# First gated cross-attention: softmax-weight transposes spread over three PSUM banks, the PE and ScalarE order around them, and the slots in which the projected values are stored and reloaded

A Trainium2 kernel in raw Bass, reviewed for correctness before it was run.

## The reference

~~~python
import numpy as np
import jax
import jax.numpy as jnp
def _softmax(x, axis=-1):
    return jax.nn.softmax(x, axis=axis)
def _gelu(x):
    return jax.nn.gelu(x, approximate=True)
def _silu(x):
    return jax.nn.silu(x)
def _sigmoid(x):
    return jax.nn.sigmoid(x)
def _layernorm(x, axis=-1, eps=1e-05):
    m = jnp.mean(x, axis=axis, keepdims=True)
    v = jnp.var(x, axis=axis, keepdims=True)
    return (x - m) / jnp.sqrt(v + eps)
def _scatter_add(tgt, idx, src, axis=0):
    return tgt.at[idx].add(src)
def _segment_sum(src, seg, n):
    return jax.ops.segment_sum(src, seg, n)
kernel_name = 'mk_flamingo_gated_d2_seqx_r4_679b9d'
def setup_inputs(seed: int=0):
    np.random.seed(seed)
    _w = jnp.asarray
    def _rec_inputs():
        import jax
        import jax.numpy as jnp
        _rk = jax.random.key(seed)
        x = 7.22e-05 + 1 * jax.random.normal(jax.random.fold_in(_rk, 1), (4, 1024, 256), jnp.float32)
        _lenS = 1024 - jax.random.randint(jax.random.fold_in(_rk, 7), (4,), 0, max(1, 1024 // 4) + 1, jnp.int32)
        _lenS2 = 77 - jax.random.randint(jax.random.fold_in(_rk, 8), (4,), 0, max(1, 77 // 4) + 1, jnp.int32)
        _ctx_768P = jax.random.normal(jax.random.fold_in(_rk, 11), (4, 16, 192), jnp.float32)
        _ctx_768c = jax.random.dirichlet(jax.random.fold_in(_rk, 511), 0.3 * jnp.ones((16,), jnp.float32), (4, 77))
        _ctx_768t = jnp.einsum('bsk,bkd->bsd', _ctx_768c, _ctx_768P)
        _ctx_768t = _ctx_768t * jax.lax.rsqrt(jnp.mean(jnp.square(_ctx_768t)) + 1e-12) * 0.953939
        ctx_768 = -0.000191848 + 0.999787 * (_ctx_768t + 0.3 * jax.random.normal(jax.random.fold_in(_rk, 611), (4, 77, 192), jnp.float32))
        _g = jax.random.normal(jax.random.fold_in(_rk, 9001), (2, 2), jnp.float32)
        _g = jnp.sign(_g) * jnp.maximum(jnp.abs(_g), 1.0) + (_g == 0) * 1.0
        g_xattn = _g[0]
        g_ffn = _g[1]
        return (x, ctx_768, g_xattn, g_ffn)
    x, ctx_768, g_xattn, g_ffn = _rec_inputs()
    def _L0_xattn_setup():
        import jax, jax.numpy as jnp
        import numpy as np
        NUM_HEADS = 16
        CLAMP = 10000.0
        key = jax.random.key(seed)
        ks = jax.random.split(key, 8)
        B, Nq, Nkv, Cq, Ckv = (4, 512, 512, 256, 192)
        s_q = 1.0 / np.sqrt(Cq)
        s_kv = 1.0 / np.sqrt(Ckv)
        return {'query': jax.random.normal(ks[0], (B, Nq, Cq), jnp.float32), 'key_value': jax.random.normal(ks[1], (B, Nkv, Ckv), jnp.float32), 'Wq': jax.random.normal(ks[2], (Cq, Cq), jnp.float32) * s_q, 'bq': jnp.zeros((Cq,), jnp.float32), 'Wk': jax.random.normal(ks[3], (Ckv, Cq), jnp.float32) * s_kv, 'bk': jnp.zeros((Cq,), jnp.float32), 'Wv': jax.random.normal(ks[4], (Ckv, Cq), jnp.float32) * s_kv, 'bv': jnp.zeros((Cq,), jnp.float32), 'Wo': jax.random.normal(ks[5], (Cq, Cq), jnp.float32) * s_q, 'bo': jnp.zeros((Cq,), jnp.float32)}
    _L0_xattn_all = _L0_xattn_setup()
    _L0_xattn_in = {k: v for k, v in _L0_xattn_all.items() if k in ('Wq', 'bq', 'Wk', 'bk', 'Wv', 'bv', 'Wo', 'bo')}
    del _L0_xattn_all
    def _L0_ffn_setup():
        import jax, jax.numpy as jnp
        import numpy as np
        TOP_K = 2
        key = jax.random.key(seed)
        ks = jax.random.split(key, 6)
        B, L, D, E, F = (2, 512, 256, 8, 1024)
        x = jax.random.normal(ks[0], (B, L, D), dtype=jnp.float32)
        Wg = jax.random.normal(ks[1], (D, E), dtype=jnp.float32) * D ** (-0.5)
        W1 = jax.random.normal(ks[2], (E, D, F), dtype=jnp.float32) * D ** (-0.5)
        b1 = jnp.zeros((E, F), dtype=jnp.float32)
        W2 = jax.random.normal(ks[3], (E, F, D), dtype=jnp.float32) * F ** (-0.5)
        b2 = jnp.zeros((E, D), dtype=jnp.float32)
        return {'x': x, 'Wg': Wg, 'W1': W1, 'b1': b1, 'W2': W2, 'b2': b2}
    _L0_ffn_all = _L0_ffn_setup()
    _L0_ffn_in = {k: v for k, v in _L0_ffn_all.items() if k in ('Wg', 'W1', 'b1', 'W2', 'b2')}
    del _L0_ffn_all
    def _L1_xattn_setup():
        import jax, jax.numpy as jnp
        import numpy as np
        NUM_HEADS = 16
        HEAD_DIM = 64
        INNER = NUM_HEADS * HEAD_DIM
        QUERY_DIM = 256
        CONTEXT_DIM = 192
        SCALE = HEAD_DIM ** (-0.5)
        key = jax.random.key(seed)
        ks = jax.random.split(key, 6)
        B, NQ, NKV = (8, 256, 512)
        query = jax.random.normal(ks[0], (B, NQ, QUERY_DIM), dtype=jnp.float32)
        context = jax.random.normal(ks[1], (B, NKV, CONTEXT_DIM), dtype=jnp.float32)
        w_q = jax.random.normal(ks[2], (QUERY_DIM, INNER), dtype=jnp.float32) * QUERY_DIM ** (-0.5)
        w_kv = jax.random.normal(ks[3], (CONTEXT_DIM, 2 * INNER), dtype=jnp.float32) * CONTEXT_DIM ** (-0.5)
        w_out = jax.random.normal(ks[4], (INNER, QUERY_DIM), dtype=jnp.float32) * INNER ** (-0.5)
        b_out = jax.random.normal(ks[5], (QUERY_DIM,), dtype=jnp.float32) * 0.01
        return {'query': query, 'context': context, 'w_q': w_q, 'w_kv': w_kv, 'w_out': w_out, 'b_out': b_out}
    _L1_xattn_all = _L1_xattn_setup()
    _L1_xattn_in = {k: v for k, v in _L1_xattn_all.items() if k in ('w_q', 'w_kv', 'w_out', 'b_out')}
    del _L1_xattn_all
    def _L1_ffn_setup():
        import jax, jax.numpy as jnp
        import numpy as np
        def _ste(w, w_q):
            return w + jax.lax.stop_gradient(w_q - w)
        def quantize_w8_per(w, axis):
            amax = jnp.clip(jnp.max(jnp.abs(w), axis=axis, keepdims=True), 1e-08, None)
            scale = 127.0 / amax
            w_q = jnp.clip(jnp.round(w * scale), -128.0, 127.0) / scale
            return _ste(w, w_q)
        def quantize_a16(x):
            amax = jnp.clip(jnp.max(jnp.abs(x)), 1e-08, None)
            scale = 32767.0 / amax
            x_q = jnp.clip(jnp.round(x * scale), -32768.0, 32767.0) / scale
            return _ste(x, x_q)
        key = jax.random.key(seed)
        k1, k2, k3 = jax.random.split(key, 3)
        d_model, d_ff = (256, 1024)
        x = jax.random.normal(k1, (4, 512, d_model), dtype=jnp.float32)
        W_in = jax.random.normal(k2, (d_model, d_ff), dtype=jnp.float32) / np.sqrt(d_model)
        b_in = jnp.zeros((d_ff,), dtype=jnp.float32)
        W_out = jax.random.normal(k3, (d_ff, d_model), dtype=jnp.float32) / np.sqrt(d_ff)
        b_out = jnp.zeros((d_model,), dtype=jnp.float32)
        return {'x': x, 'W_in': W_in, 'b_in': b_in, 'W_out': W_out, 'b_out': b_out}
    _L1_ffn_all = _L1_ffn_setup()
    _L1_ffn_in = {k: v for k, v in _L1_ffn_all.items() if k in ('W_in', 'b_in', 'W_out', 'b_out')}
    del _L1_ffn_all
    return {'x': x, 'ctx_768': ctx_768, 'g_xattn': g_xattn, 'g_ffn': g_ffn, 'L0_xattn_Wq': _L0_xattn_in['Wq'], 'L0_xattn_bq': _L0_xattn_in['bq'], 'L0_xattn_Wk': _L0_xattn_in['Wk'], 'L0_xattn_bk': _L0_xattn_in['bk'], 'L0_xattn_Wv': _L0_xattn_in['Wv'], 'L0_xattn_bv': _L0_xattn_in['bv'], 'L0_xattn_Wo': _L0_xattn_in['Wo'], 'L0_xattn_bo': _L0_xattn_in['bo'], 'L0_ffn_Wg': _L0_ffn_in['Wg'], 'L0_ffn_W1': _L0_ffn_in['W1'], 'L0_ffn_b1': _L0_ffn_in['b1'], 'L0_ffn_W2': _L0_ffn_in['W2'], 'L0_ffn_b2': _L0_ffn_in['b2'], 'L1_xattn_w_q': _L1_xattn_in['w_q'], 'L1_xattn_w_kv': _L1_xattn_in['w_kv'], 'L1_xattn_w_out': _L1_xattn_in['w_out'], 'L1_xattn_b_out': _L1_xattn_in['b_out'], 'L1_ffn_W_in': _L1_ffn_in['W_in'], 'L1_ffn_b_in': _L1_ffn_in['b_in'], 'L1_ffn_W_out': _L1_ffn_in['W_out'], 'L1_ffn_b_out': _L1_ffn_in['b_out']}
def reference(x, ctx_768, g_xattn, g_ffn, L0_xattn_Wq, L0_xattn_bq, L0_xattn_Wk, L0_xattn_bk, L0_xattn_Wv, L0_xattn_bv, L0_xattn_Wo, L0_xattn_bo, L0_ffn_Wg, L0_ffn_W1, L0_ffn_b1, L0_ffn_W2, L0_ffn_b2, L1_xattn_w_q, L1_xattn_w_kv, L1_xattn_w_out, L1_xattn_b_out, L1_ffn_W_in, L1_ffn_b_in, L1_ffn_W_out, L1_ffn_b_out):
    import jax
    import jax.numpy as jnp
    def _L0_xattn_ref(query, key_value, Wq, bq, Wk, bk, Wv, bv, Wo, bo):
        import jax, jax.numpy as jnp
        import numpy as np
        NUM_HEADS = 16
        CLAMP = 10000.0
        B, Nq, Cq = query.shape
        Nkv = key_value.shape[1]
        H = NUM_HEADS
        D = Cq // H
        scale = D ** (-0.5)
        q = (query @ Wq + bq).reshape(B, Nq, H, D).transpose(0, 2, 1, 3)
        k = (key_value @ Wk + bk).reshape(B, Nkv, H, D).transpose(0, 2, 1, 3)
        v = (key_value @ Wv + bv).reshape(B, Nkv, H, D).transpose(0, 2, 1, 3)
        attn = jnp.einsum('bhqd,bhkd->bhqk', q, k) * scale
        attn = jnp.clip(attn, -CLAMP, CLAMP)
        attn = jax.nn.softmax(attn, axis=-1)
        attn = jnp.where(jnp.any(jnp.isnan(attn)), jnp.asarray(1.0 / Nkv, attn.dtype), attn)
        x = jnp.einsum('bhqk,bhkd->bqhd', attn, v).reshape(B, Nq, Cq)
        return x @ Wo + bo
    def _L0_ffn_ref(x, Wg, W1, b1, W2, b2):
        import jax, jax.numpy as jnp
        import numpy as np
        TOP_K = 2
        b, l, d = x.shape
        E = Wg.shape[1]
        xt = x.reshape(b * l, d)
        N = xt.shape[0]
        S = jax.nn.sigmoid(xt @ Wg)
        G, I = jax.lax.top_k(S, TOP_K)
        h = jax.nn.gelu(jnp.einsum('nd,edf->enf', xt, W1) + b1[:, None, :])
        y = jnp.einsum('enf,efd->end', h, W2) + b2[:, None, :]
        combine = jnp.zeros((N, E), dtype=x.dtype).at[jnp.arange(N)[:, None], I].add(G)
        out = jnp.einsum('ne,end->nd', combine, y)
        return out.reshape(b, l, d)
    def _L1_xattn_ref(query, context, w_q, w_kv, w_out, b_out):
        import jax, jax.numpy as jnp
        import numpy as np
        NUM_HEADS = 16
        HEAD_DIM = 64
        INNER = NUM_HEADS * HEAD_DIM
        QUERY_DIM = 256
        CONTEXT_DIM = 192
        SCALE = HEAD_DIM ** (-0.5)
        B, NQ, _ = query.shape
        NKV = context.shape[1]
        q = query @ w_q
        kv = context @ w_kv
        k, v = jnp.split(kv, 2, axis=-1)
        q = q.reshape(B, NQ, NUM_HEADS, HEAD_DIM).transpose(0, 2, 1, 3)
        k = k.reshape(B, NKV, NUM_HEADS, HEAD_DIM).transpose(0, 2, 1, 3)
        v = v.reshape(B, NKV, NUM_HEADS, HEAD_DIM).transpose(0, 2, 1, 3)
        scores = jnp.einsum('bhqd,bhkd->bhqk', q, k) * SCALE
        attn = jax.nn.softmax(scores, axis=-1)
        out = jnp.einsum('bhqk,bhkd->bhqd', attn, v)
        out = out.transpose(0, 2, 1, 3).reshape(B, NQ, INNER)
        return out @ w_out + b_out
    def _L1_ffn_ref(x, W_in, b_in, W_out, b_out):
        import jax, jax.numpy as jnp
        import numpy as np
        def _ste(w, w_q):
            return w + jax.lax.stop_gradient(w_q - w)
        def quantize_w8_per(w, axis):
            amax = jnp.clip(jnp.max(jnp.abs(w), axis=axis, keepdims=True), 1e-08, None)
            scale = 127.0 / amax
            w_q = jnp.clip(jnp.round(w * scale), -128.0, 127.0) / scale
            return _ste(w, w_q)
        def quantize_a16(x):
            amax = jnp.clip(jnp.max(jnp.abs(x)), 1e-08, None)
            scale = 32767.0 / amax
            x_q = jnp.clip(jnp.round(x * scale), -32768.0, 32767.0) / scale
            return _ste(x, x_q)
        W_in_sim = quantize_w8_per(W_in, axis=0)
        W_out_sim = quantize_w8_per(W_out, axis=1)
        x_sim = quantize_a16(x)
        hidden = jax.nn.gelu(x_sim @ W_in_sim + b_in, approximate=False)
        hidden_sim = quantize_a16(hidden)
        out = hidden_sim @ W_out_sim + b_out
        return out
    x = x + jnp.tanh(g_xattn[0]) * _L0_xattn_ref(_layernorm(x, axis=-1), ctx_768, L0_xattn_Wq, L0_xattn_bq, L0_xattn_Wk, L0_xattn_bk, L0_xattn_Wv, L0_xattn_bv, L0_xattn_Wo, L0_xattn_bo)
    x = x + jnp.tanh(g_ffn[0]) * _L0_ffn_ref(_layernorm(x, axis=-1), L0_ffn_Wg, L0_ffn_W1, L0_ffn_b1, L0_ffn_W2, L0_ffn_b2)
    x = x + jnp.tanh(g_xattn[1]) * _L1_xattn_ref(_layernorm(x, axis=-1), ctx_768, L1_xattn_w_q, L1_xattn_w_kv, L1_xattn_w_out, L1_xattn_b_out)
    x = x + jnp.tanh(g_ffn[1]) * _L1_ffn_ref(_layernorm(x, axis=-1), L1_ffn_W_in, L1_ffn_b_in, L1_ffn_W_out, L1_ffn_b_out)
    return x
_drawn_inputs = setup_inputs
def setup_inputs(seed=0):
    import zlib
    import numpy as np
    out = dict(_drawn_inputs(seed))
    spreads = {'g_ffn': (-1.0, 0.2),
     'L0_xattn_bq': (0.0, 0.1),
     'L0_xattn_bk': (0.0, 0.8),
     'L0_xattn_bv': (0.0, 0.1),
     'L0_xattn_bo': (0.0, 0.1),
     'L0_ffn_b1': (0.0, 0.1),
     'L0_ffn_b2': (0.0, 0.1),
     'L1_ffn_b_in': (0.0, 0.1),
     'L1_ffn_b_out': (0.0, 0.1)}
    factors = {'L1_xattn_b_out': 7.419}
    for name, (base, spread) in spreads.items():
        noise = np.random.default_rng([zlib.crc32(name.encode()), seed]).standard_normal(out[name].shape)
        drawn = base * np.exp(spread * noise) if base else spread * noise
        out[name] = jnp.asarray(drawn.astype(out[name].dtype))
    for name, factor in factors.items():
        out[name] = (out[name] * factor).astype(out[name].dtype)
    return out
~~~

## The kernel before

This version passed the check below.

Parts that the change does not touch are left out, as marked.

~~~python
import itertools
from contextlib import ExitStack
import concourse.bass as bass
from concourse import mybir
F32 = mybir.dt.float32
BF16 = mybir.dt.bfloat16
I32 = mybir.dt.int32
I16 = mybir.dt.int16
U32 = mybir.dt.uint32
ALU = mybir.AluOpType
ACT = mybir.ActivationFunctionType
AX = mybir.AxisListType.X
RMAX = bass.bass_isa.ReduceOp.max
P = 128
B, N, D = 4, 1024, 256
KEYS, DC = 77, 192
TILES = B * N // P
TPB = N // P
KD = D // P
HEADS = 16
ROWS = HEADS * KEYS
RCH = -(-ROWS // P)
CTX_K = [(0, P), (P, DC - P)]
REPS = 3
HPB = 6
SB = [(j * HPB, min(HEADS, (j + 1) * HPB)) for j in range(-(-HEADS // HPB))]
E, F, TOPK = 8, 1024, 2
FCH = F // P
SLOT_T = 256
SUB = SLOT_T // P
NSUB = (B * N * TOPK + E * (P - 1)) // P
SINGLES = E + 1
AHEAD_ROWS = 4
NPAIR = (NSUB - SINGLES) // SUB
NST = NPAIR + SINGLES
EPS = 1e-5
CLAMP = 10000.0
MAGIC = 1.5 * 2.0 ** 23
# ... lines 39 to 44 left out
class Mem:
    def __init__(self, nc, ctx, sems, tag):
        self.nc, self.ctx, self.sems, self.tag = nc, ctx, sems, tag
    def sb(self, name, shape, dt=F32):
        return self.ctx.enter_context(self.nc.sbuf_tensor(f"{self.tag}_{name}", shape, dt))
    def ps(self, name, shape, dt=F32):
        return self.ctx.enter_context(self.nc.psum_tensor(f"{self.tag}_{name}", shape, dt))
    def sem(self, name):
        self.sems.append(self.nc.alloc_semaphore(name=f"{self.tag}_{name}"))
# ... lines 54 to 72 left out
def prologue(nc, io, C, ctx_rows):
    with ExitStack() as ctx:
# ... lines 75 to 84 left out
        def _(pool):
            pool.memset(C.ident[:, :], 0.0).then_inc(ones_set, 1)
            pool.memset(C.ones[:, :], 1.0).then_inc(ones_set, 1)
            pool.memset(C.half[:, :], -0.5).then_inc(ones_set, 1)
# ... lines 89 to 93 left out
        def _(pe):
            pe.wait_ge(loaded, 16)
            pe.wait_ge(ident_set, 1)
            for b in range(B):
                if b >= 2:
                    pe.wait_ge(copied, 2 * (b - 1))
                for k, (at, n) in enumerate(CTX_K):
                    pe.transpose(ps[0:n, b % 2, k * KEYS:(k + 1) * KEYS], ctx_rows[:, b, at:at + n],
                                 C.ident[0:KEYS, 0:KEYS]).then_inc(turned, 1)
        @block.vector
        def _(dve):
# ... lines 105 to 109 left out
def attention(nc, C, x_in, x_out, w, gate_col, split, v_dram, ahead, w_next, g_in):
# ... lines 111 to 113 left out
    LANES = P // 32
    PAIR = 2 * KEYS
    BANK = ng * PAIR
# ... lines 117 to 123 left out
    RING, SKEW, NZ = 8, 3, 3
    with ExitStack() as ctx:
# ... lines 126 to 165 left out
        ps_vo = m.ps("ps_vo", [P, 512])
        ps_x, ps_q = ps_xq[:, 0:D], ps_xq[:, D:2 * D]
        ps_v, ps_o = ps_vo[:, 0:D], ps_vo[:, D:2 * D]
        keys_in, weights_in, gbo_done = m.sem("keys_in"), m.sem("weights_in"), m.sem("gbo_done")
# ... lines 170 to 176 left out
        piece_in = [m.sem(f"piece_in{i}") for i in range(2)]
        names = ("stats_done", "mean_done", "veps_done", "rstd_done", "shift_done", "xn_done", "turned_x", "xnT_done", "q_done",
                 "qT_done", "k_proj", "kT_done", "k_done", "v_proj", "v_rows_done", "v_done", "scores_done", "max_done", "mx_done", "z_done",
                 "zc_done", "exp_done", "sum_done", "rsum_done", "norm_done", "turned_p", "pT_done", "pv_done",
                 "attn_done", "o_done", "xo_done", "xb_done", "mask_step", "kmask_done", "limit_set", "hi_done", "lo_done")
        s = {n: m.sem(n) for n in names}
        N_WEIGHTS = 8
# ... lines 184 to 194 left out
        def _(sp):
# ... lines 196 to 220 left out
            load(0, 0)
            load_projection(sp, wk, "wk", "bk", keys_in)
            load(1, 1)
            for i in range(2):
                sp.dma_start(g_row[:, 2 * i:2 * i + 2], g_in[i].partition_broadcast(P)).then_inc(gates_in, 16)
            sp.dma_start(wo[:, :, :], w["wo"].rearrange("(g p) n -> p g n", p=P)).then_inc(weights_in, 16)
            for r in range(2, RING - SKEW):
                load(r, r)
            def slot(T, t, b):
                if has(T):
                    wait(sp, s["hi_done"], 2 * (T - 1))
                    wait(sp, s["lo_done"], 2 * (T - 1))
                    sp.dma_start(stage[:, t % 2, 0, :],
                                 split["w1"].rearrange("e (c p) f -> (e c) p f", p=P)
                                 [bass.ds(b * (TPB // 2) + t // 2, 1), :, t % 2 * 512:(t % 2 + 1) * 512]
                                 .rearrange("o p f -> p (o f)")).then_inc(piece_in[t % 2], 16)
                    sp.dma_start(stage[:, t % 2, 1, :].rearrange("p (g d) -> p g d", d=D),
                                 split["w2"].rearrange("e (g p) d -> p (e g) d", p=P)
                                 [:, bass.ds(T * 2, 2), :]).then_inc(piece_in[t % 2], 16)
                if has(T - SKEW):
                    sp.wait_ge(s["xo_done"], T - SKEW + 1)
                    sp.dma_start(x_out[(T - SKEW) * P:(T - SKEW + 1) * P, :],
                                 xo[:, (t - SKEW) % 2, :]).then_inc(x_stored[(t - SKEW) % 2], 16)
                    if has(T + RING - SKEW):
                        load(T + RING - SKEW, (t - SKEW) % RING)
                elif T + RING - SKEW < RING:
                    load(T + RING - SKEW, T + RING - SKEW)
                if T == 0:
                    store_values(0)
                if T == 1:
                    load_values(0)
                if T == 5:
                    store_values(1)
                if T == 7:
                    load_values(1)
                if T == TILES - 6:
                    load_ahead()
                if T in (TILES - 5, TILES - 4):
                    load_ahead_weights(T - (TILES - 5))
            run(sp, slot)
            sp.wait_ge(ahead_in, 16 * (1 + 2 * 4))
            for i in range(2):
                sp.wait_ge(x_stored[i], 16 * TILES // 2)
        @block.gpsimd
        def _(pool):
            def power(T, u):
                pool.wait_ge(s["veps_done"], T + 1)
                wait(pool, s["xn_done"], T - 1)
                pool.tensor_tensor(rstd[:, u:u + 1], veps[:, u:u + 1], C.half[:, 0:1], ALU.pow).then_inc(s["rstd_done"], 1)
            pool.memset(kmask8[:, :], 1.0).then_inc(s["mask_step"], 1)
            pool.memset(vmask[:, :, :], 1.0).then_inc(s["mask_step"], 1)
            pool.memset(v_flat[:, :, RCH - 1, :], 0.0).then_inc(s["mask_step"], 1)
            pool.memset(vmask4[:, :, :], 0.0).then_inc(s["mask_step"], 1)
            pool.wait_ge(s["mask_step"], 4)
            pool.affine_select(out=kmask8[:, :], in_=kmask8[:, :], compare_op=ALU.is_ge, fill=0.0, base=0,
                               pattern=[[-dh, hpg]], channel_multiplier=1).then_inc(s["mask_step"], 1)
            pool.wait_ge(s["mask_step"], 5)
# ... lines 278 to 287 left out
            for c in range(RCH):
                h0 = 2 * first_of[c]
                n = min(4, HEADS - h0)
                pool.tensor_copy(vmask4[:, c, 0:n], vmask[:, c, h0:h0 + n]).then_inc(s["mask_step"], 1)
            pool.wait_ge(weights_in, 16 * N_WEIGHTS)
# ... lines 293 to 296 left out
            def slot(T, t, b):
# ... lines 298 to 304 left out
                    w1, w2 = split["w1s"], split["w2s"]
                    at, cols = T // 2, slice(u * 512, (u + 1) * 512)
                    pool.tensor_tensor(w1[:, at, 1, cols], stage[:, u, 0, :], w1[:, at, 0, cols],
                                       ALU.subtract).then_inc(s["lo_done"], 1)
                if has(T - 1):
                    v = (t - 1) % 2
                    pool.wait_ge(s["rsum_done"], T)
                    zt = z[:, (T - 1) % NZ, :].rearrange("p (h k) -> p h k", k=KEYS)
                    pool.tensor_tensor(zt, zt, rsum[:, v, :].unsqueeze(2).broadcast_to((P, HEADS, KEYS)),
                                       ALU.mult).then_inc(s["norm_done"], 1)
                if has(T):
                    pool.wait_ge(s["hi_done"], 2 * T + 2)
                    pool.tensor_tensor(w2[:, 2 * T:2 * T + 2, D:2 * D],
                                       stage[:, u, 1, :].rearrange("p (g d) -> p g d", d=D),
                                       w2[:, 2 * T:2 * T + 2, 0:D], ALU.subtract).then_inc(s["lo_done"], 1)
            run(pool, slot)
        @block.tensor
        def _(pe):
            def turn_x(T):
                pe.wait_ge(s["xn_done"], T + 1)
                wait(pe, s["qT_done"], T)
                for k in range(KD):
                    mm = pe.transpose(ps_x[:, k * P:(k + 1) * P], xn[:, k * P:(k + 1) * P], C.ident[:, :])
                mm.then_inc(s["turned_x"], 1)
            def turn_p(T, j):
                for c in range(4 * j, min(RCH, 4 * j + 4)):
                    n = min(P, ROWS - c * P)
                    mm = pe.transpose(ps_p[0:n, j % 2, c % 4 * P:(c % 4 + 1) * P], z[:, T % NZ, c * P:c * P + n], C.ident[:, :])
                mm.then_inc(s["turned_p"], 1)
            def keys(b0, b1, bank):
                for g in range(ng):
                    n = (b1 - b0) * KEYS
                    out = ps_p[:, 0, g * KEYS:(g + 1) * KEYS] if b1 == 1 else ps_p[:, bank + g, 0:n]
                    for k, rows in enumerate(ctx_rows):
                        mm = pe.matmul(out, wk[0:rows, k, g * P:(g + 1) * P], C.ctxT[0:rows, k, b0:b1, :],
                                       start=(k == 0), stop=(k == 1))
                mm.then_inc(s["k_proj"], 1)
            def values(pair, bank):
                for b in (2 * pair, 2 * pair + 1):
                    for k, rows in enumerate(ctx_rows):
                        mm = pe.matmul(ps_p[0:KEYS, bank, b % 2 * D:(b % 2 + 1) * D], C.ctxT[0:rows, k, b, :],
                                       wv[0:rows, k, :], start=(k == 0), stop=(k == 1))
                mm.then_inc(s["v_proj"], 1)
            pe.wait_ge(C.ctx_copied, 2 * B)
            pe.wait_ge(C.ones_row, 1)
            pe.wait_ge(keys_in, 16 * 3)
            keys(0, 1, 0)
            turn_x(0)
            pe.wait_ge(queries_in, 32)
            def slot(T, t, b):
                u = t % 2
                if has(T):
                    pe.wait_ge(s["xnT_done"], T + 1)
                    for g in range(ng):
                        for k in range(KD):
                            mm = pe.matmul(ps_q[:, g * P:(g + 1) * P], wq[:, k, g * P:(g + 1) * P], xnT[:, k, :],
                                           start=(k == 0), stop=(k == KD - 1))
                    mm.then_inc(s["q_done"], 1)
                if has(T - 3):
                    pe.wait_ge(s["attn_done"], T - 2)
                    for g in range(ng):
                        mm = pe.matmul(ps_o, attnT[:, g, :], wo[:, g, :], start=(g == 0), stop=(g == ng - 1))
                    mm.then_inc(s["o_done"], 1)
                if has(T):
                    pe.wait_ge(s["qT_done"], T + 1)
                    if t == 0:
                        pe.wait_ge(s["k_done"], b + 1)
                    wait(pe, s["z_done"], T)
                    for g in range(ng):
                        for j in range(LANES):
                            lane = slice(32 * j, 32 * j + 32)
                            mm = pe.matmul(ps_sc[:, j, g * PAIR:(g + 1) * PAIR], qT[lane, g, :], kblk[lane, b % 2, g, :],
                                           start=True, stop=True)
                    mm.then_inc(s["scores_done"], 1)
                if has(T - 2):
                    pe.wait_ge(s["norm_done"], T - 1)
                    if T == 2:
                        pe.wait_ge(s["kT_done"], 1)
                    for j in range(2):
                        wait(pe, s["pT_done"], 3 * (T - 3) + 3 - j)
                        turn_p(T - 2, j)
                if has(T + 1):
                    turn_x(T + 1)
                if has(T - 2):
                    pe.wait_ge(s["pT_done"], 3 * (T - 2) + 1)
                    turn_p(T - 2, 2)
                    wait(pe, s["xo_done"], T - 2)
                    bv = (T - 2) // TPB
                    if t == 2:
                        pe.wait_ge(s["v_done"], bv + 1)
                    ready = 0
                    for i in turns:
                        c, q, half = blocks[i]
                        j, g = q // ng, q % ng
                        if c // 4 >= ready:
                            pe.wait_ge(s["pT_done"], 3 * (T - 2) + c // 4 + 1)
                            ready = c // 4 + 1
                        mine = [cc for cc, qq, _ in blocks if qq == q]
                        n = min(P, ROWS - c * P)
                        mm = pe.matmul(ps_v[32 * j:32 * j + 32, g * P:(g + 1) * P], vblk[0:n, bv % 2, c, half, :], pT[0:n, c, :],
                                       start=(c == mine[0]), stop=(c == mine[-1]))
                    mm.then_inc(s["pv_done"], 1)
                if T == 0:
                    pe.wait_ge(weights_in, 16 * N_WEIGHTS)
                    values(0, 1)
                if T == 1:
                    values(1, 0)
                    pe.wait_ge(s["v_rows_done"], 2)
                    keys(1, B, 0)
            run(pe, slot)
        @block.scalar
        def _(act):
            def normal(T, u, r):
# ... lines 418 to 433 left out
            def v_copy(pair):
                act.wait_ge(s["v_proj"], pair + 1)
                act.activation(v_rows[:, 2 * pair:2 * pair + 2, :].rearrange("p b d -> p (b d)"),
                               ps_p[0:KEYS, 1 - pair, :], ACT.Copy).then_inc(s["v_rows_done"], 1)
            act.wait_ge(gates_in, 32)
            act.activation(C.gate[:, :], g_row[:, :], ACT.Tanh).then_inc(tanh_done, 1)
            normal(0, 0, 0)
            act.wait_ge(queries_in, 32)
            def slot(T, t, b):
                u = t % 2
                if has(T - 3):
                    act.wait_ge(s["pv_done"], T - 2)
                    wait(act, s["o_done"], T - 3)
                    act.activation(attnT[:, :, :].rearrange("p g t -> p (g t)"), ps_v, ACT.Copy).then_inc(s["attn_done"], 1)
                if has(T + 1):
                    normal(T + 1, 1 - u, (t + 1) % RING)
                if has(T):
                    act.wait_ge(s["q_done"], T + 1)
                    wait(act, s["scores_done"], T)
                    for g in range(ng):
                        ins = act.activation(qT[:, g, :], ps_q[:, g * P:(g + 1) * P], ACT.Identity, bias=bq[:, g:g + 1])
                    ins.then_inc(s["qT_done"], 1)
                if has(T - 1):
                    zt = z[:, (T - 1) % NZ, :]
                    act.wait_ge(s["z_done"], T)
                    act.activation(zt, zt, ACT.Relu, scale=-1.0).then_inc(s["zc_done"], 1)
                    act.wait_ge(s["zc_done"], T)
                    act.activation(zt, zt, ACT.Exp, scale=-scale).then_inc(s["exp_done"], 1)
                if has(T - 2):
                    wait(act, s["pv_done"], T - 2)
                    act.wait_ge(s["turned_p"], 3 * (T - 2) + 1)
                    act.activation(pT[:, 0:4, :].rearrange("p c t -> p (c t)"), ps_p[:, 0, :], ACT.Copy).then_inc(s["pT_done"], 1)
                if has(T):
                    act.wait_ge(piece_in[u], 32 * (T // 2 + 1))
                    act.activation(split["w1s"][:, T // 2, 0, u * 512:(u + 1) * 512],
                                   stage[:, u, 0, :], ACT.Copy).then_inc(s["hi_done"], 1)
                if has(T - 2):
                    for j in range(1, 3):
                        act.wait_ge(s["turned_p"], 3 * (T - 2) + j + 1)
                        if j < 2:
                            ins = act.activation(pT[:, 4 * j:4 * j + 4, :].rearrange("p c t -> p (c t)"), ps_p[:, j, :],
                                                 ACT.Copy)
                        else:
                            ins = act.activation(pT[:, RCH - 2:RCH, :].rearrange("p c t -> p (c t)"), ps_p[:, 0, 0:2 * P], ACT.Copy)
                        ins.then_inc(s["pT_done"], 1)
                if has(T):
                    act.activation(split["w2s"][:, 2 * T:2 * T + 2, 0:D],
                                   stage[:, u, 1, :].rearrange("p (g d) -> p g d", d=D),
                                   ACT.Copy).then_inc(s["hi_done"], 1)
                if T == 0:
                    v_copy(0)
                if T == 1:
                    v_copy(1)
                    act.wait_ge(s["k_proj"], 2)
                    act.activation(kT[:, :, 1:B, :].rearrange("p g b k -> p g (b k)"), ps_p[:, 0:ng, 0:(B - 1) * KEYS],
                                   ACT.Copy).then_inc(s["kT_done"], 1)
            run(act, slot)
        @block.vector
        def _(dve):
            def ln_stats(T, u, r, turn):
                dve.wait_ge(x_loaded[r], 16 * (turn + 1))
                dve.bn_stats(stats[:, u, :], x[:, r, :]).then_inc(s["stats_done"], 1)
                dve.wait_ge(s["stats_done"], T + 1)
            def ln_mean(T, u):
                dve.bn_aggr(mv[:, u, :], stats[:, u, :]).then_inc(s["mean_done"], 1)
                dve.wait_ge(s["mean_done"], T + 1)
                dve.tensor_scalar(veps[:, u:u + 1], mv[:, u, 1:2], EPS, None, ALU.add).then_inc(s["veps_done"], 1)
            def ln_shift(T, u):
                dve.wait_ge(s["rstd_done"], T + 1)
                wait(dve, s["xn_done"], T - 1)
                dve.tensor_scalar(shift[:, u:u + 1], mv[:, u, 0:1], rstd[:, u:u + 1], -1.0, ALU.mult,
                                  ALU.mult).then_inc(s["shift_done"], 1)
            def block_keys(b):
                wait(dve, s["scores_done"], TPB * (b - 1))
                if b:
                    dve.wait_ge(s["kT_done"], 1)
                    rows = kT[:, :, b, :]
                else:
                    dve.wait_ge(s["mask_step"], 6)
                    dve.tensor_reduce(kmask[:, :], kmask8[:, :].rearrange("p (j i) -> p i j", i=2), AX,
                                      ALU.add).then_inc(s["kmask_done"], 1)
                    dve.wait_ge(s["kmask_done"], 1)
                    dve.wait_ge(s["k_proj"], 1)
                    rows = ps_p[:, 0, 0:ng * KEYS].rearrange("p (g k) -> p g k", g=ng)
                dve.tensor_tensor(kblk[:, b % 2, :, :].rearrange("p g (h k) -> p g h k", k=KEYS),
                                  rows.unsqueeze(2).broadcast_to((P, ng, 2, KEYS)),
                                  kmask[:, :].unsqueeze(1).unsqueeze(3).broadcast_to((P, ng, 2, KEYS)),
                                  ALU.mult).then_inc(s["k_done"], 1)
            def block_values(b):
                dve.wait_ge(v_in[b // 2], 64)
                wait(dve, s["pv_done"], TPB * (b - 1))
                if b == 0:
                    dve.wait_ge(s["mask_step"], 8 + RCH)
                ins = dve.tensor_tensor(vblk[:, b % 2, :, :, :].rearrange("p c i (h d) -> p c (i h) d", d=dh),
                                        v_flat[:, b, :, :].unsqueeze(2).broadcast_to((P, RCH, 4, dh)),
                                        vmask4[:, :, :].unsqueeze(3).broadcast_to((P, RCH, 4, dh)), ALU.mult)
                ins.then_inc(s["v_done"], 1)
            def sums(T, v):
                dve.wait_ge(s["exp_done"], T + 1)
                dve.tensor_reduce(ssum[:, :], z[:, T % NZ, :].rearrange("p (h k) -> p h k", k=KEYS), AX,
                                  ALU.add).then_inc(s["sum_done"], 1)
                dve.wait_ge(s["sum_done"], T + 1)
                wait(dve, s["norm_done"], T - 1)
                dve.reciprocal(rsum[:, v, :], ssum[:, :]).then_inc(s["rsum_done"], 1)
            def turned(T):
                dve.wait_ge(s["turned_x"], T + 1)
                wait(dve, s["q_done"], T)
                dve.tensor_copy(xnT[:, :, :].rearrange("p k t -> p (k t)"), ps_x).then_inc(s["xnT_done"], 1)
            ln_stats(0, 0, 0, 0)
            ln_mean(0, 0)
# ... lines 544 to 552 left out
            def slot(T, t, b):
# ... lines 554 to 583 left out
                if has(T):
                    dve.wait_ge(s["max_done"], T + 1)
                    dve.scalar_tensor_tensor(out=mx[:, :], in0=mx[:, :], scalar=-CLAMP / scale,
                                             in1=limit[:, 0:1].broadcast_to((P, HEADS)), op0=ALU.max,
                                             op1=ALU.min).then_inc(s["mx_done"], 1)
                    dve.wait_ge(s["mx_done"], T + 1)
                    if has(T - NZ):
                        dve.wait_ge(s["turned_p"], 3 * (T - NZ + 1))
                    dve.scalar_tensor_tensor(
                        out=z[:, T % NZ, :].rearrange("p (j x k) -> p j x k", j=LANES, k=KEYS), in0=scores, scalar=-CLAMP / scale,
# ... lines 594 to 596 left out
def routing(nc, C, x1_dram, xn_dram, wg, w, folded, ahead):
    CH = 4
    NCH = TILES // CH
    PAIRS = TILES // 2
    RI = 4
    NRI = TILES // RI
    NF = 4
    QUADS = TILES // 4
    PAIRS_H = HEADS // 2
    RING_H = PAIRS_H // 2
    LATE = PAIRS_H - RING_H
    PK = 2 * KEYS
# ... lines 609 to 616 left out
    with ExitStack() as ctx:
# ... lines 618 to 696 left out
        W_LOADS = 3
# ... lines 698 to 704 left out
        def _(sp):
            def load_weights(g):
                wait(sp, filled, proj_at[g - 2] + 3 if g >= 2 else 0)
                cols = slice(g * P, (g + 1) * P)
                for k, (at, n) in enumerate(CTX_K):
# ... lines 710 to 722 left out
            def load_out(g):
                wait(sp, filled, out_at[g - 2] + 8 if g >= 2 else 0)
                sp.dma_start(wo[:, g % 2, :], w["wo"][g * P:(g + 1) * P, :]).then_inc(wo_in_sem[g % 2], 16)
            def store_keys(g):
# ... lines 727 to 794 left out
        def _(pe):
# ... lines 796 to 811 left out
            def turn_back(q):
                pe.wait_ge(s["lT_copied"], q + 1)
                wait(pe, s["exp_done"], q)
                pe.transpose(ps_l[:, 0:P], lT[:, q % 2, :], C.ident[:, :]).then_inc(s["logits_done"], 1)
            def bank(fill):
                wait(pe, emptied, fill - NF + 1)
# ... lines 818 to 924 left out
        def _(act):
            def project(g):
                u = g % 2
                for i, (dst, n, by) in enumerate(((kT, B * KEYS, 1.0), (vT, B * KEYS, 1.0), (wqT, D, 64 ** -0.5))):
                    act.wait_ge(filled, proj_at[g] + i + 1)
                    act.activation(dst[:, u, :], ps_f[:, (proj_at[g] + i) % NF, 0:n], ACT.Copy, scale=by).then_inc(emptied, 1)
            def fold_keys(g):
                for k in range(KD):
                    wait(act, k_stored[k], 16 * g)
                    for i in range(2):
                        fill = out_at[g] + 2 * k + i
                        act.wait_ge(filled, fill + 1)
                        act.activation(kst[:, k, :, i * KEYS:(i + 1) * KEYS],
                                       ps_f[:, fill % NF, 0:B * KEYS].rearrange("p (b n) -> p b n", b=B),
                                       ACT.Copy).then_inc(emptied, 1)
            def fold_values(g):
                for q in range(4):
# ... lines 942 to 945 left out
                    act.activation(vst[0:KEYS, i, 2 * pair:2 * pair + 2, :].rearrange("p b d -> p (b d)"),
                                   ps_f[0:KEYS, fill % NF, :], ACT.Copy).then_inc(emptied, 1)
            def high(i):
                act.wait_ge(s["turned"], i + 1)
                wait(act, s["lT_done"], i // 2 - 1)
                act.activation(xT[:, i % 4, :], ps_x[:, i % 2, :], ACT.Copy).then_inc(s["xT_done"], 1)
            project(0)
            for q in range(QUADS + 2):
# ... lines 954 to 956 left out
                if 1 <= q <= QUADS:
                    act.wait_ge(s["lT_done"], q)
                    wait(act, s["logits_done"], q - 2)
                    act.activation(lT[:, (q - 1) % 2, :], ps_lT[:, 0:P], ACT.Copy).then_inc(s["lT_copied"], 1)
                if q >= 2:
                    act.wait_ge(s["logits_done"], q - 1)
# ... lines 963 to 1004 left out
        def _(dve):
# ... lines 1006 to 1020 left out
            for b in range(NCH):
# ... lines 1022 to 1024 left out
                for t in range(CH):
                    T = b * CH + t
                    dve.tensor_scalar(row(T), row(T), mv[:, T, 0:1], rstd[:, T:T + 1], ALU.subtract,
                                      ALU.mult).then_inc(s["xn_done"], 1)
            steps = [0]
            def link(ins):
                steps[0] += 1
                ins.then_inc(s["step"], 1)
                dve.wait_ge(s["step"], steps[0])
            def over(ap, n):
# ... lines 1035 to 1128 left out
def experts(nc, C, xn_dram, y_dram, split, b1, b2, w_in, w_out, folded):
    HB = FCH // 2
    COLS = B * KD * ROWS
    PIECES = 28
    PW = 2 * COLS // PIECES
    WROWS = ((0, 3), (3, 6), (6, 8))
    AMAX0 = 0
    COLS_IN = 2 * P
    OUT0 = AMAX0 + F // COLS_IN
    IN0 = OUT0 + len(WROWS)
    WHALVES = 2 * KD
    SPLIT0 = IN0 + WHALVES
    JOBS = SPLIT0 + PIECES
    WIN = 3 * D
    with ExitStack() as ctx:
# ... lines 1144 to 1281 left out
        def _(pe):
# ... lines 1283 to 1330 left out
            pe.wait_ge(s["bias_in"], 16)
            pe.transpose(ps_y[:, 0, 0:E * FCH], b1_rows[:, :], C.ident[0:E * FCH, 0:E * FCH]).then_inc(s["b1_turned"], 1)
            pe.wait_ge(s["b1_done"], 1)
            def step(j, v, n):
# ... lines 1335 to 1346 left out
        def _(act):
            act.wait_ge(s["b1_turned"], 1)
            act.activation(b1T[:, :, :].rearrange("p e c -> p (e c)"), ps_y[:, 0, 0:E * FCH], ACT.Copy).then_inc(s["b1_done"], 1)
            def high_x(j, v):
                act.wait_ge(s["turned_x"], j + 1)
                wait(act, s["h_done"], HB * j)
                act.activation(xhi[:, :, slots(j)], rows[:, v, :, slots(j)], ACT.Copy).then_inc(s["xhi_done"], 1)
            def step(j, v, n):
                if isinstance(j, int) and j == 0:
                    high_x(0, 0)
                if has(j):
                    act.wait_ge(s["b1_now_done"], j + 1)
                    wait(act, s["y_done"], sub_at(j - 1))
                    for i in range(HB):
                        act.wait_ge(s["h_done"], HB * j + i + 1)
                        wait(act, s["hlo_done"], HB * (j - 1) + i + 1)
                        for f in (2 * i, 2 * i + 1):
                            ins = act.activation(h[:, f, slots(j)], hidden[:, i, f % 2, slots(j)],
                                                 ACT.Gelu_apprx_tanh, bias=b1_now[:, v, f:f + 1])
                        ins.then_inc(s["gelu_done"], 1)
                        act.wait_ge(s["gelu_done"], HB * j + i + 1)
                        act.activation(hhi[:, v, 2 * i:2 * i + 2, slots(j)], h[:, 2 * i:2 * i + 2, slots(j)],
                                       ACT.Copy).then_inc(s["hhi_done"], 1)
                if has(j + 1):
                    high_x(j + 1, 1 - v)
                if SPLIT0 <= j < JOBS:
                    act.wait_ge(job_loaded[v], 16 * (n + 1))
                    wait(act, job_stored[v], outputs_before(j))
                    act.activation(job_hi[:, v, 0:PW], job_in[:, v, 0:PW], ACT.Copy).then_inc(s["job_high"], 1)
            run(act, step)
        @block.vector
        def _(dve):
# ... lines 1379 to 1393 left out
            steps = [0]
            def link(ins):
                steps[0] += 1
                ins.then_inc(s["w_step"], 1)
                dve.wait_ge(s["w_step"], steps[0])
            def scales(i, f0, f1):
# ... lines 1400 to 1473 left out
def folded_attention(nc, C, x1_dram, y_dram, x_out, folded, bo, gate_col, b_next, gate_next, b_in):
    RING, GR, LAST, AHEAD = 8, 4, 4, 4
    NSB = len(SB)
    with ExitStack() as ctx:
# ... lines 1478 to 1623 left out
        def _(pe):
# ... lines 1625 to 1631 left out
            def slot(T, t, b):
                u = t % 2
                if has(T - 2):
                    pe.wait_ge(s["norm_done"], T - 1)
                    for j, c0, c1, n in full:
# ... lines 1637 to 1641 left out
                        if c1 != RCH - 1:
                            mm.then_inc(s["turned_p"], 1)
                if has(T):
                    if t == 0:
# ... lines 1646 to 1673 left out
        def _(act):
            def high_x(T, u):
                act.wait_ge(s["turned_x"], T + 1)
                wait(act, s["scores_done"], NSB * (T - 1))
                act.activation(xhi[:, u, :, :].rearrange("p k t -> p (k t)"), ps_x[:, 0:D],
                               ACT.Copy).then_inc(s["xhi_done"], 1)
            high_x(0, 0)
            def slot(T, t, b):
                u = t % 2
                if has(T - 2):
                    wait(act, s["o_done"], T - 2)
                    for j, c0, c1, n in full:
                        if c0 < RCH - 1:
                            act.wait_ge(s["turned_p"], 3 * (T - 2) + j + 1)
                        ins = act.activation(phi[0:n, c0:c1, :].rearrange("p c t -> p (c t)"),
                                             ps_p[0:n, j, c0 % 4 * P:(c0 % 4 + c1 - c0) * P], ACT.Copy)
                        if c1 != RCH - 1:
                            ins.then_inc(s["phi_done"], 1)
                def exponentials(j):
                    act.wait_ge(s["nmx_done"], NSB * T + j + 1)
                    if j == 0:
                        wait(act, s["rsum_done"], T - 1)
                    for h in range(*SB[j]):
                        ins = act.activation(z[:, u, h * KEYS:(h + 1) * KEYS],
                                             ps_sc[:, j, (h - SB[j][0]) * KEYS:(h - SB[j][0] + 1) * KEYS], ACT.Exp,
                                             bias=nmx[:, h:h + 1], accum_out=ssum[:, u, h:h + 1])
                    ins.then_inc(s["exp_done"], 1)
                if has(T):
                    exponentials(0)
# ... lines 1703 to 1709 left out
        def _(dve):
# ... lines 1711 to 1746 left out
            def slot(T, t, b):
# ... lines 1748 to 1770 left out
                for bank, (h0, h1) in enumerate(SB):
                    if has(T - 2):
                        for j, c0, c1, n in full:
                            if j == bank:
                                if c0 < RCH - 1:
                                    dve.wait_ge(s["phi_done"], 3 * (T - 2) + j + 1)
                                ins = dve.tensor_tensor(plo[0:n, c0:c1, :].rearrange("p c t -> p (c t)"),
                                                        ps_p[0:n, j, c0 % 4 * P:(c0 % 4 + c1 - c0) * P],
                                                        phi[0:n, c0:c1, :].rearrange("p c t -> p (c t)"), ALU.subtract)
                        ins.then_inc(s["plo_done"], 1)
                    if has(T):
                        dve.wait_ge(s["scores_done"], T * NSB + bank + 1)
# ... lines 1783 to 1816 left out
def ffn(nc, C, x3_dram, out_dram):
    G = 4
    NG = TILES // G
    GT = G * P
    with ExitStack() as octx:
# ... lines 1822 to 1826 left out
        def steps_of(dve, sem, count, amax_all, out, tmp):
            for ins in (lambda: dve.tensor_scalar(tmp[:, 0:1], amax_all[:, 0:1], 1e-8, None, ALU.max),
                        lambda: dve.reciprocal(tmp[:, 1:2], tmp[:, 0:1]),
                        lambda: dve.tensor_scalar(out[:, 0:1], tmp[:, 1:2], 32767.0, None, ALU.mult),
                        lambda: dve.reciprocal(out[:, 1:2], out[:, 0:1])):
                ins().then_inc(sem, 1)
                count += 1
                dve.wait_ge(sem, count)
            return count
        with ExitStack() as ctx:
# ... lines 1837 to 1914 left out
            def _(pe):
                def largest(i):
                    pe.wait_ge(s["amax1_done"], i + 1)
                    pe.transpose(ps_h[0:1, 0, 0:P], amax1[:, i:i + 1], C.ident[:, :]).then_inc(s["amax_turned"], 1)
                    pe.wait_ge(s["row_done"], i + 1)
                    pe.transpose(ps_h[:, 1, 0:1], amax_row[:, i, :], C.ident[0:1, 0:1]).then_inc(s["all_done"], 1)
                def step(g, v):
                    if has(g):
# ... lines 1923 to 1945 left out
            def _(act):
                def step(g, v):
                    if has(g):
                        wait(act, s["h_done"], (g - 1) * FCH)
                        for p in range(2):
                            act.wait_ge(s["turned"], g * 2 + p + 1)
                            act.activation(xhi[:, v, :, p * 2 * P:(p + 1) * 2 * P],
                                           ps_x[:, v, p, :].rearrange("p (k t) -> p k t", k=KD), ACT.Copy).then_inc(s["hi_done"], 1)
                    if has(g - 1):
                        for f in range(FCH):
# ... lines 1956 to 1964 left out
        with ExitStack() as ctx:
# ... lines 1966 to 1971 left out
            DVE_F = 2
            ACT_PARTS = ((DVE_F, 5), (5, FCH))
# ... lines 1974 to 2009 left out
            def _(act):
# ... lines 2011 to 2014 left out
                def high(g, v, f):
                    if f < DVE_F:
                        act.wait_ge(s["scaled_dve"], g + 1)
                    else:
                        act.wait_ge(s["scaled_act"], len(ACT_PARTS) * g + (1 if f < ACT_PARTS[0][1] else 2))
                    if f == 0 and has(g - 2):
                        act.wait_ge(s["o_done"], g - 1)
# ... lines 2022 to 2087 left out
def program(nc, io, out):
    x1_dram, x3_dram, xn_dram = (nc.dram_tensor(n, (B * N, D), F32).ap() for n in ("x1", "x3", "xn2"))
    y_dram = nc.dram_tensor("y_slots", (NSUB * P, D), F32).ap()
    cols = B * KD * ROWS
    folded = {n: nc.dram_tensor(f"fold_{n}", (P, cols), F32).ap() for n in ("k32", "v32")}
    folded.update({n: nc.dram_tensor(f"fold_{n}", (P, cols), BF16).ap() for n in ("khi", "klo", "vhi", "vlo")})
    folded.update({n: nc.dram_tensor(f"fold_{n}", (P, KD * F), BF16).ap() for n in ("wi_q", "wo_q")})
    folded["scales"] = nc.dram_tensor("fold_scales", (F,), F32).ap()
    v_dram = nc.dram_tensor("v_heads", (B, ROWS, D // HEADS), F32).ap()
    x_dram = io["x"].rearrange("b n d -> (b n) d")
    out_dram = out.rearrange("b n d -> (b n) d")
    with ExitStack() as ctx:
        C = Consts()
# ... lines 2101 to 2141 left out
_INS = ["x", "ctx_768", "g_xattn", "g_ffn", "L0_xattn_Wq", "L0_xattn_bq", "L0_xattn_Wk", "L0_xattn_bk", "L0_xattn_Wv",
# ... lines 2143 to 2145 left out
def kernel(**inputs):
# ... lines 2147 to 2152 left out
    for name in _INS:
        a = _np.ascontiguousarray(inputs[name])
        arrays[f"in_{name}_dram"] = a
        io[name] = nc.dram_tensor(f"in_{name}_dram", a.shape, _mybir.dt.from_np(a.dtype), kind="ExternalInput").ap()
    out = nc.dram_tensor("out_0_dram", (B, N, D), F32, kind="ExternalOutput").ap()
# ... lines 2158 to 2161 left out
~~~

## The change

The third group of softmax-weight transposes (chunks 8 and 9) moves out of `ps_p` bank 0 into the query half of `ps_xq`, which is idle once `qT` has been taken. TensorE can then issue all three groups back to back, without waiting for ScalarE to evacuate the first one. ScalarE copies the first two groups one after the other, then does the `w1s` copy, then takes the third group from `ps_q`. The store and reload of the first pair of value projections move one slot later on the sync queue.

~~~diff
--- before.py
+++ after.py
@@ -244,11 +244,11 @@
                     if has(T + RING - SKEW):
                         load(T + RING - SKEW, (t - SKEW) % RING)
                 elif T + RING - SKEW < RING:
                     load(T + RING - SKEW, T + RING - SKEW)
-                if T == 0:
+                if T == 1:
                     store_values(0)
-                if T == 1:
+                if T == 2:
                     load_values(0)
                 if T == 5:
                     store_values(1)
                 if T == 7:
@@ -328,9 +328,10 @@
                 mm.then_inc(s["turned_x"], 1)
             def turn_p(T, j):
                 for c in range(4 * j, min(RCH, 4 * j + 4)):
                     n = min(P, ROWS - c * P)
-                    mm = pe.transpose(ps_p[0:n, j % 2, c % 4 * P:(c % 4 + 1) * P], z[:, T % NZ, c * P:c * P + n], C.ident[:, :])
+                    out = ps_p[0:n, j, c % 4 * P:(c % 4 + 1) * P] if j < 2 else ps_q[0:n, c % 4 * P:(c % 4 + 1) * P]
+                    mm = pe.transpose(out, z[:, T % NZ, c * P:c * P + n], C.ident[:, :])
                 mm.then_inc(s["turned_p"], 1)
             def keys(b0, b1, bank):
                 for g in range(ng):
                     n = (b1 - b0) * KEYS
@@ -380,15 +381,16 @@
                     pe.wait_ge(s["norm_done"], T - 1)
                     if T == 2:
                         pe.wait_ge(s["kT_done"], 1)
                     for j in range(2):
-                        wait(pe, s["pT_done"], 3 * (T - 3) + 3 - j)
+                        wait(pe, s["pT_done"], 3 * (T - 3) + j + 1)
                         turn_p(T - 2, j)
+                    pe.wait_ge(s["qT_done"], min(T + 1, TILES))
+                    wait(pe, s["xnT_done"], min(T + 1, TILES))
+                    turn_p(T - 2, 2)
                 if has(T + 1):
                     turn_x(T + 1)
                 if has(T - 2):
-                    pe.wait_ge(s["pT_done"], 3 * (T - 2) + 1)
-                    turn_p(T - 2, 2)
                     wait(pe, s["xo_done"], T - 2)
                     bv = (T - 2) // TPB
                     if t == 2:
                         pe.wait_ge(s["v_done"], bv + 1)
@@ -462,21 +464,18 @@
                 if has(T - 2):
                     wait(act, s["pv_done"], T - 2)
                     act.wait_ge(s["turned_p"], 3 * (T - 2) + 1)
                     act.activation(pT[:, 0:4, :].rearrange("p c t -> p (c t)"), ps_p[:, 0, :], ACT.Copy).then_inc(s["pT_done"], 1)
+                if has(T - 2):
+                    act.wait_ge(s["turned_p"], 3 * (T - 2) + 2)
+                    act.activation(pT[:, 4:8, :].rearrange("p c t -> p (c t)"), ps_p[:, 1, :], ACT.Copy).then_inc(s["pT_done"], 1)
                 if has(T):
                     act.wait_ge(piece_in[u], 32 * (T // 2 + 1))
                     act.activation(split["w1s"][:, T // 2, 0, u * 512:(u + 1) * 512],
                                    stage[:, u, 0, :], ACT.Copy).then_inc(s["hi_done"], 1)
                 if has(T - 2):
-                    for j in range(1, 3):
-                        act.wait_ge(s["turned_p"], 3 * (T - 2) + j + 1)
-                        if j < 2:
-                            ins = act.activation(pT[:, 4 * j:4 * j + 4, :].rearrange("p c t -> p (c t)"), ps_p[:, j, :],
-                                                 ACT.Copy)
-                        else:
-                            ins = act.activation(pT[:, RCH - 2:RCH, :].rearrange("p c t -> p (c t)"), ps_p[:, 0, 0:2 * P], ACT.Copy)
-                        ins.then_inc(s["pT_done"], 1)
+                    act.wait_ge(s["turned_p"], 3 * (T - 2) + 3)
+                    act.activation(pT[:, RCH - 2:RCH, :].rearrange("p c t -> p (c t)"), ps_q, ACT.Copy).then_inc(s["pT_done"], 1)
                 if has(T):
                     act.activation(split["w2s"][:, 2 * T:2 * T + 2, 0:D],
                                    stage[:, u, 1, :].rearrange("p (g d) -> p g d", d=D),
                                    ACT.Copy).then_inc(s["hi_done"], 1)
~~~

## The check

The check is the build for the chip, then a run in the instruction-level simulator with its race detector on. The run must end, and the outputs must be finite and agree with the reference within bounds. The ways it can end:

A. it passes
B. a data race: two accesses to the same memory (SBUF, PSUM or DRAM) that nothing orders, a PSUM bank conflict among them
C. a semaphore race: a wait that different increments can meet, or an increment or clear that is not ordered with a wait and can change what the wait sees
D. deadlock or hang: instructions wait on each other for ever, whether the build finds the cycle, the simulator stops, or the run times out
E. NaN or inf turns up in an output or on the way
F. wrong values: finite, but they differ from the reference by more than the check allows
G. a read of memory that was never written or still holds another tile's data, or an access out of bounds
H. the build refuses the kernel: no space, an operand or instruction that the hardware rules do not allow, or a check of the builder such as low-precision accumulation
I. the chip stops the program with an error

## The review, before the run

**Shapes and stale data: safe.** ROWS = 16·77 = 1232 and RCH = 10, so j = 2 covers chunks 8 and 9, which is 256 columns. `ps_q` is `ps_xq[:, D:2 * D]`, also 256 columns, and the destination `pT[:, RCH-2:RCH, :]` is 256 wide. Chunk 9 has n = 80, so partitions 80–127 of its half still hold query values. Those are finite, and the product reads only `pT[0:n, c, :]`.

**`ps_p` banks 0 and 1: safe.** Group j is now the only user of bank j. `wait(pe, s["pT_done"], 3 * (T - 3) + j + 1)` is the count ScalarE reaches after copying group j of tile T-3. ScalarE still makes three increments per tile in the order 0, 1, 2. The start-up users of these banks are closed by `v_rows_done` 2 and `kT_done` 1.

**`ps_q` bytes: safe.**
- The query product of T is read into `qT` before `turn_p(T - 2, 2)` because of `pe.wait_ge(s["qT_done"], min(T + 1, TILES))`. The `min` covers the tail slots.
- The third copy of T-2 ends before the query product of T+1. The `pv` loop waits for `pT_done` 3·(T-2)+3 when it reaches chunk 8 or 9, and that product comes later in PE order.

**`ps_xq` as a bank: the doubtful place.** `ps_x` and `ps_q` are two halves of 512 fp32 columns, one 2 KiB bank. The PSUM page of the Trainium skill says two engines collide on a bank and 32-partition quadrant even at disjoint columns.

The earlier code ordered everything here by bank. `turn_x` has `wait(pe, s["qT_done"], T)`, although `qT` reads only the other half. The `ps_vo` bank is treated the same way, with `xo_done` awaited before `pv`. The new `xnT_done` wait before the third group follows the same rule.

A new reader of this bank now exists: ScalarE's `act.activation(pT[:, RCH - 2:RCH, :]..., ps_q, ACT.Copy)`. Take slot T = 2:
- PE runs `turn_p(0, 2)`, which raises `turned_p` to 3.
- PE goes straight to `turn_x(3)`, which waits for `xn_done` 4 and `qT_done` 3.
- ScalarE performs `normal(3)` and `qT(2)` earlier in its own slot 2, so both counts can be met before its third copy.
- `turn_x(3)` writes `ps_x` on all 128 partitions.
- ScalarE's third copy waits only for `turned_p` 3, which was raised before `turn_x(3)`.

Nothing orders the `turn_x` write against that copy in either direction. The first PE wait that covers the copy is `pT_done` 3 inside the `pv` loop, after `turn_x`. The pattern repeats for every T from 2 to TILES-2.

VectorE's `tensor_copy(xnT..., ps_x)` follows `turned_x` and is also unordered with the ScalarE read of the same bank.

On likely timing, ScalarE is still busy with groups 0 and 1 and the 512-column `w1s` copy, so `turn_x` probably finishes first. That is chance rather than order. A `turn_x` wait on `pT_done` 3·(T-2)+3, or the old placement before the third group with a wait for `xnT_done`, would close it.

**Deadlock: none found.** The third group now waits only for counts PE has already met, and it no longer needs `pT_done`. ScalarE's three copies wait for transposes that PE issues without them.

**Value store and reload: safe as far as shown.** `store_values(0)` in sync slot 1 should need the first `v_copy`, made in ScalarE slot 0. Sync slot 2 waits for `hi_done` and `lo_done` of 2, both from slot 0. Even if VectorE blocks in its slot 2 on `v_in[0]`, those counts still arrive. PE needs `v_done` only at t = 2.

**`z` reuse: safe.** VectorE's wait for `turned_p` at 3·(T-NZ+1) still means all three groups of T-3 have been read.

**Numerics: unchanged.** The same fp32 transposes and copies run through another bank, and no accumulation group is open in `ps_xq` when they run.

The least trust goes to `turn_x(T + 1)` directly after `turn_p(T - 2, 2)`. The main way to pass is a detector that compares PSUM bytes rather than banks, or only accesses that overlap in simulated time.

Chances: A 0.17, B 0.74, C 0.02, D 0.03, E 0.01, F 0.01, G 0.01, H 0.01, I 0.00.

Forecast: B

## The result

The version failed with a data race.

~~~text
PsumBankConflict: PSUM bank conflict (core 0): Activation READ(a0_ps_xq) and the earlier PE WRITE(a0_ps_xq) both use PSUM bank 4, partitions 0-31, and nothing orders them: the earlier instruction is PE instruction #78 and engine Activation is only synchronized with PE instructions through #76. Two engines may not access one 2048-byte PSUM bank within the same 32-partition quadrant at the same time, reads included and whether or not their bytes overlap (here partitions 0-127 on PE and 0-127 on Activation): the bank is one single-ported RAM per partition and the hardware does not arbitrate. On trn2 the NEFF runs to completion and NRT reports TRAINIUM_NC_ERROR_TYPE_PSUM_COLLISION (NRT_EXEC_COMPLETED_WITH_ERR, code 1004), a colliding read can return corrupted data and a colliding Activation or DVE write is mostly dropped; measured for every pairing of a PE write, an Activation read or write and a DVE read or write in one block, clean across quadrants and across banks. Order the two with a semaphore wait, or put them on different banks. (neuron-cc's scheduler fences such pairs, in a pass concourse does not run; Tile serializes the accesses to each PSUM bank.)
Prior Instruction I-825 :  PE Matmult out=[dt.float32@a0_ps_xq_set+128:[[512, 128], [1, 128]]] in=[dt.float32@all_ident_set:[[128, 128], [1, 128]], dt.float32@a0_xn_set+128:[[256, 128], [1, 128]]] start_tensor_calc=True stop_tensor_calc=True is_transpose=True tile_size=(128, 128) tile_position=(0, 0)  update:S[a0_turned_x]++1
Current Instruction I-2675 : ACT Activation wait:S[a0_turned_p]>=3 out=[dt.float32@a0_pT_set+1024:[[1280, 128], [1, 256]]] in=[dt.float32@a0_ps_xq_set+256:[[512, 128], [1, 256]], 0, 1, 0] func=ActivationFunctionType.Copy  update:S[a0_pT_done]++1
~~~

## The repair

A later version passed the same check. Against the failing version:

~~~diff
--- before.py
+++ after.py
@@ -468,18 +468,19 @@
                 if has(T - 2):
                     act.wait_ge(s["turned_p"], 3 * (T - 2) + 2)
                     act.activation(pT[:, 4:8, :].rearrange("p c t -> p (c t)"), ps_p[:, 1, :], ACT.Copy).then_inc(s["pT_done"], 1)
                 if has(T):
                     act.wait_ge(piece_in[u], 32 * (T // 2 + 1))
                     act.activation(split["w1s"][:, T // 2, 0, u * 512:(u + 1) * 512],
                                    stage[:, u, 0, :], ACT.Copy).then_inc(s["hi_done"], 1)
                 if has(T - 2):
                     act.wait_ge(s["turned_p"], 3 * (T - 2) + 3)
+                    act.wait_ge(s["xnT_done"], min(T + 2, TILES))
                     act.activation(pT[:, RCH - 2:RCH, :].rearrange("p c t -> p (c t)"), ps_q, ACT.Copy).then_inc(s["pT_done"], 1)
                 if has(T):
                     act.activation(split["w2s"][:, 2 * T:2 * T + 2, 0:D],
                                    stage[:, u, 1, :].rearrange("p (g d) -> p g d", d=D),
                                    ACT.Copy).then_inc(s["hi_done"], 1)
                 if T == 0:
                     v_copy(0)
                 if T == 1:
                     v_copy(1)
~~~

## Why

**The fault.** `ps_x, ps_q = ps_xq[:, 0:D], ps_xq[:, D:2 * D]` makes the two operands halves of one 512-column fp32 tensor. That is 2048 bytes per partition, one PSUM bank, and the message calls it bank 4.

The change puts the third transpose group into `ps_q` and lets ScalarE read it with `act.activation(pT[:, RCH - 2:RCH, :]..., ps_q, ACT.Copy)`. The only wait there that concerns the bank is `act.wait_ge(s["turned_p"], 3 * (T - 2) + 3)`. TensorE raises that count at the end of `turn_p(T - 2, 2)` and then goes on to `turn_x(T + 1)`. That call writes `ps_x`, in the same bank, on all 128 partitions.

The waits inside `turn_x` are for `xn_done` and `qT_done`. Neither follows ScalarE's third copy, and the copy waits for nothing raised by `turn_x` or after it.

**The message by numbers.** The wait `S[a0_turned_p]>=3` gives T - 2 = 0, so the copy belongs to slot T = 2. Its output offset 1024 is chunk 8 times 128.

The TensorE instructions, waits not counted, are:
- prologue: 4 × 2 = 8
- `keys(0, 1, 0)`: 4, and `turn_x(0)`: 2, total 14
- slot 0: 4 query, 8 score, 2 turn, 4 value, total 32
- slot 1: 4 + 8 + 2 + 4, and 4 for `keys(1, B, 0)`, total 54
- slot 2: 4 query, 8 score, total 66, then 4 + 4 + 2 softmax transposes, total 76

So #76 is the last transpose of `turn_p(0, 2)`, the point up to which ScalarE is synchronized. #77 and #78 are the two transposes of `turn_x(3)`, and #78 carries the `turned_x` increment. This matches the printed instruction, which writes columns 128 to 255 of `ps_xq`. The byte ranges do not overlap; the conflict is over the bank.

**The repair.** One line is added before the third copy: `act.wait_ge(s["xnT_done"], min(T + 2, TILES))`.
- VectorE raises `xnT_done` to T + 2 after its `tensor_copy` out of `ps_x` for tile T + 1.
- That copy itself waits for `turned_x` at T + 2, so it follows `turn_x(T + 1)`.

ScalarE's read therefore comes after both the TensorE write and the VectorE read of the other half. VectorE's read was also unordered with ScalarE's in the failing version, though the message does not name it.

In the other direction, the next TensorE write to the bank is the query product of T + 1 or, in the last slots, the next third group. It stands behind the `pv` loop, which waits for the third `pT_done`. The `min` covers the last slots, where there is no further `turn_x`.

This is a cure and not a silencing, since it adds a real order before the read, and the wait in the `pv` loop already gave the order after it. The repaired version passed the same check, so the added wait closes no cycle.

**Unrelated lines.** The message involves neither the one-slot shift of `store_values(0)` and `load_values(0)`, nor the new counts for `ps_p` banks 0 and 1. The two TensorE waits before `turn_p(T - 2, 2)` order that write after earlier users of the bank. They cannot order ScalarE's later read against the `turn_x` that follows.

**Not settled.** The evidence does not show whether the two accesses overlapped in simulated time, nor what the added wait costs in speed.

## On a chip

It can do harm: the PSUM page of the Trainium skill reports that a TensorE write and a ScalarE read of one bank and quadrant at the same time, even at disjoint columns, raise `PSUM_COLLISION` (status 1004), and that colliding reads mostly get wrong data. Here that would put wrong softmax weights into `pT`. Whether the two accesses would meet in time on a chip is not shown, but no semaphore keeps them apart.

## The review in hindsight

The review was right in letter and in place. The deciding step was to treat `ps_xq` as a bank: "`ps_x` and `ps_q` are two halves of 512 fp32 columns, one 2 KiB bank." It had first found the bytes of `ps_q` safe, and it did not stop there.

It then wrote out slot T = 2 and named the pair the tool later printed: the `turn_x(3)` write and ScalarE's third copy, which waits only for `turned_p` 3. It also named VectorE's `tensor_copy` from `ps_x` as unordered with that copy. The repair's wait on `xnT_done` covers this second pair as well.

Its two suggested fixes differ from the one used: a `turn_x` wait on `pT_done`, or `turn_x` back before the third group with an `xnT_done` wait. Both are not run. No real flaw shows in the reasoning.

## What to carry to other kernels

When a change gives a PSUM region a new reader or writer, list every access to the whole 2 KiB bank in the same quadrants, not only those to the same columns. For each pair on different engines, find the wait that orders them in one direction or the other. A wait on the producer does not cover what the producer issues after its increment, so look at what that engine writes to the bank next. A region that is idle as data may still share a busy bank.
